# A change to a kernel

A Trainium2 kernel in raw Bass for eight cores. Each change is traced through the code before it is run; then its result is given, and at the end why.

## The inputs

From the reference program:

~~~python
kernel_name = 'mk_sandwich_d1_jaxref_2048_ff61f4'
~~~

The reference program's inputs, by name, type and shape, before any split over the cores:

~~~text
L0_attn_hidden_states: float32 [2, 4096, 2048]
L0_attn_wq: float32 [2048, 2048]
L0_attn_bq: float32 [2048]
L0_attn_wk: float32 [2048, 2048]
L0_attn_bk: float32 [2048]
L0_attn_wv: float32 [2048, 2048]
L0_attn_bv: float32 [2048]
L0_attn_wo: float32 [2048, 2048]
L0_attn_bo: float32 [2048]
L0_ffn_W1: float32 [8192, 2048]
L0_ffn_W2: float32 [2048, 8192]
L0_ffn_W3: float32 [8192, 2048]
~~~

## The kernel

This version passes the check below. Parts that the changes do not touch are left out, as marked.

~~~python
import numpy as np
import ml_dtypes
import contextlib
import concourse.bass as bass
import concourse.mybir as mybir
from concourse.bass_utils import run_bass_kernel_spmd
F32 = mybir.dt.float32
BF16 = mybir.dt.bfloat16
AF = mybir.ActivationFunctionType
ALU = mybir.AluOpType
bfloat16 = ml_dtypes.bfloat16
N_CORES = 8
D = 2048
HF = 8192
NH = 16
DH = 128
SB = 4096
SP = 1024
# ... lines 19 to 34 left out
NF = 32
# ... lines 36 to 40 left out
def butterfly_plan():
    plan, waiting, done = [], [], {}
    for w in range(NF + 8):
        f = w - 2
        if 0 <= f < NF:
# ... lines 46 to 52 left out
        if w >= NF + 1:
# ... lines 54 to 56 left out
def build_program():
    nc = bass.Bass("TRN2", target_bir_lowering=False)
    x_all = nc.dram_tensor("x_all", [SB, D], F32, kind="ExternalInput").ap()
# ... lines 60 to 63 left out
    w13 = nc.dram_tensor("w13", [NF, 128, 8192], F32, kind="ExternalInput").ap()
    w2b = nc.dram_tensor("w2b", [16, 128, 8192], F32, kind="ExternalInput").ap()
    bcols = nc.dram_tensor("bcols", [128, 48], F32, kind="ExternalInput").ap()
    brow = nc.dram_tensor("brow", [1, D], F32, kind="ExternalInput").ap()
    consts = nc.dram_tensor("consts", [128, 256], BF16, kind="ExternalInput").ap()
    out = nc.dram_tensor("out", [SP, D], F32, kind="ExternalOutput").ap()
# ... lines 70 to 72 left out
    kd = nc.dram_tensor("kd", [NH, 128, 3072], BF16).ap()
    vd = nc.dram_tensor("vd", [NH, 128, SB], BF16).ap()
    rsd = nc.dram_tensor("rsd", [NH, SP], F32).ap()
    yd = nc.dram_tensor("yd", [SP, D], F32).ap()
    hd = nc.dram_tensor("hd", [64, 128, SP], BF16).ap()
    od = nc.dram_tensor("od", [SP, D], F32).ap()
    sb_const = nc.alloc_sbuf_tensor("sb_const", [128, 8], F32)
    nc.const_aps.register(F32, 0.0, sb_const[:, 0:1])
    nc.const_aps.register(F32, EXP_SHIFT, sb_const[:, 1:2])
    nc.const_aps.register(F32, EPS, sb_const[:, 2:3])
    sb_ident = nc.alloc_sbuf_tensor("sb_ident", [128, 128], BF16)
    sb_h128 = nc.alloc_sbuf_tensor("sb_h128", [128, 128], BF16)
    sb_bcol = nc.alloc_sbuf_tensor("sb_bcol", [128, 48], F32)
# ... lines 86 to 91 stand in the diff
    XB = [at(f"XB{i}", 16 * SP, BF16, 32 * i) for i in range(2)]
    T = at("T", 3 * 4096, BF16, 64)
    raw = [at(f"raw{i}", 8192, BF16, 88 + 16 * i) for i in range(2)]
    Sw = [at(f"Sw{i}", 8192, BF16, 120 + 16 * i) for i in range(2)]
    xf = [at(f"xf{i}", D, F32, 152 + 8 * i) for i in range(2)] + [at(f"xe{i}", D, F32, 32 + 8 * i) for i in range(4)]
    xn = [at(f"xn{i}", D, BF16, 168 + 4 * i) for i in range(2)]
    stg = [at(f"stg{i}", 4096, BF16, 176 + 8 * i) for i in range(2)]
    sc = [[at(f"sc{z}{i}", 512, F32, 192 + 6 * z + 2 * i) for i in range(3)] for z in range(2)]
    attnT = at("attnT", NH * SP, BF16, 0)
# ... lines 101 to 105 left out
    QT = [at(f"QT{i}", SP, BF16, 164 + 2 * i) for i in range(4)]
    K0 = [at(f"K0{i}", SP, BF16, (172, 174, 112, 114)[i]) for i in range(4)]
    VB = [at(f"VB{i}", SB, BF16, 176 + 8 * i) for i in range(2)]
    P = [at(f"P{i}", SP, BF16, 104 + 2 * i) for i in range(4)]
    R = [at(f"R{i}", SP, BF16, 136 + 2 * i) for i in range(7)]
    rinvb = at("rinvb", SP, F32, 198)
    Oun = [at("Oun0", SP, F32, 116), at("Oun1", SP, F32, 202)]
    Wo = at("Wo", 4 * 8192, BF16, 32)
    bo = at("bo", D, F32, 96)
# ... lines 115 to 123 stand in the diff
    hp = [at(f"hp{i}", 512, BF16, 88 + i) for i in range(4)]
    HADDR = [92 + 2 * i for i in range(6)] + [160 + 2 * i for i in range(22)]
    hslot = [at(f"hs{i}", SP, BF16, a) for i, a in enumerate(HADDR)]
    draw = [at("draw0", 8192, BF16, 32), at("draw1", 8192, BF16, 16)]
    comb = [at("comb0", 8192, BF16, 0), at("comb1", 8192, BF16, 48)] * 7 + [None, at("comb2", 8192, BF16, 104)]
    comb[14] = comb[0]
    dstg = [at(f"dstg{i}", 512, F32, 84 + 2 * i) for i in range(4)]
    hre = [at(f"hre{i}", SP, BF16, 104 + 2 * i) for i in range(28)] + [at(f"hrx{i}", SP, BF16, 64 + 2 * i) for i in range(10)]
    sb_dst = at("sb_dst", 192, F32, 82)
    ROWS = (32, 16, 120, 48)
    ob = [at(f"ob{i}", D, F32, a) for i, a in enumerate(ROWS)]
    yb = [at(f"yb{i}", D, F32, a + 8) for i, a in enumerate(ROWS)]
# ... lines 136 to 138 left out
    WEAVE = ([("P1", (2 * k, 2 * k + 1)) for k in range(4)] + [("P2", (2 * k, 2 * k + 1)) for k in range(4)]
             + [("P6", (2 * k, 2 * k + 1)) for k in range(4)] + [("P7", (0, 1)), ("P7", (2, 3))]
             + [("P5", (2 * k, 2 * k + 1)) for k in range(4)] + [("P7", (4, 5)), ("P7", (6, 7))]
             + [("P3", (2 * k, 2 * k + 1)) for k in range(4)] + [("P4", (k,)) for k in range(8)])
    JOINS = ("P6", "P5", "P3", "P4")
    def weight_part(p, rw, sw, kj, w, off):
        if p in ("P1", "P2", "P4"):
            q = {"P1": 0, "P2": 1, "P4": 3}[p]
            return rw[:, off + q * 8 * w + kj * w:off + q * 8 * w + (kj + 1) * w]
        i = {"P5": 0, "P6": 1, "P7": 2, "P3": 3}[p]
        return sw[:, off + i * 8 * w + kj * w:off + i * 8 * w + (kj + 1) * w]
    def token_part(p, xb, t, kj, c0, n):
        if p in ("P5", "P6", "P4"):
            o = {"P5": 0, "P6": 1, "P4": 2}[p] * 4096 + kj * 512 + c0
            return t[:, o:o + n]
        half, far = {"P1": (0, 0), "P2": (1, 0), "P3": (1, 1), "P7": (0, 1)}[p]
        o = (half * 8 + kj) * SP + far * 512 + c0
# ... lines 156 to 161 left out
    for w in range(NF + 2):
# ... lines 163 to 175 left out
        if w < NF:
# ... lines 177 to 200 left out
    def sem(name):
        return stack.enter_context(nc.semaphore(name))
    with stack:
# ... lines 204 to 237 left out
        s_tree = sem("s_tree")
        s_rs = sem("s_rs")
        s_rc = sem("s_rc")
        s_rst = sem("s_rst")
        s_rb = sem("s_rb")
        s_oe = sem("s_oe")
        s_oa = sem("s_oa")
        s_nrm = sem("s_nrm")
# ... lines 246 to 256 stand in the diff
        s_ytp = sem("s_ytp")
# ... lines 258 to 263 stand in the diff
        s_us = sem("s_us")
        s_ua = sem("s_ua")
        s_uh = sem("s_uh")
        s_hm = sem("s_hm")
        s_he = sem("s_he")
        s_bf = sem("s_bf")
        s_hst = [sem(f"s_hst{i}") for i in range(4)]
        s_hr = [sem(f"s_hr{i}") for i in range(4)]
# ... lines 272 to 281 left out
        s_y2 = sem("s_y2")
        s_fin = sem("s_fin")
# ... lines 284 to 286 left out
        def x_row(m):
            return GROUP[m // 8] * SP + (m % 8) * 128
# ... lines 289 to 300 left out
        ws_total = [16 * sum(1 for z in range(c + 1) if z % 2 == c % 2 and ((CHUNKS[z][0] == 0 and CHUNKS[z][1] == "k") or (CHUNKS[z][0] == 1 and CHUNKS[z][1] == "v"))) for c in range(NC)]
        def keeps(c):
            n, kind, i = CHUNKS[c]
            return (n == 0 and kind == "k") or (n == 1 and kind == "v")
        def raw_free(e, c):
            if c >= 2:
                chunk_done(e, c - 2)
                if ws_total[c - 2]:
# ... lines 309 to 314 stand in the diff
            @block.gpsimd
            def _(e):
                e.dma_start(out=raw[1][:, :], in_=wvb[0]).then_inc(s_rawv, 16)
                for c, (n, kind, i) in enumerate(CHUNKS):
                    if c == 0:
                        e.wait_ge(s_x[5], 16)
                    if c == 1:
                        e.wait_ge(s_vp, 8)
# ... lines 323 to 325 left out
                    elif cast_load(c):
# ... lines 327 to 344 left out
                            e.dma_start(out=wo_bf[b // 2 - 1, :, z * 2048:(z + 1) * 2048],
                                        in_=wob[b // 2 - 1, :, z * 2048:(z + 1) * 2048]).then_inc(s_wc, 16)
                e.wait_ge(s_wc, 16 * 16)
                e.wait_ge(s_pj, 7 * NB)
                e.dma_start(out=bo[:, :], in_=brow[0:1, :].partition_broadcast(128)).then_inc(s_bo, 16)
                for c in range(4):
                    for z in range(4):
# ... lines 352 to 363 stand in the diff
                    elif u == 1:
                        e.wait_ge(s_um, FM * 32)
                    else:
                        e.wait_ge(s_cb, 8 * (u - 1))
                    e.dma_start(out=draw[u % 2][:, :], in_=w2b[ch * 4 + g]).then_inc(s_dr[u % 2], 16)
                for r in range(8):
                    e.wait_ge(s_fin, r + 1)
# ... lines 371 to 374 left out
            def _(e):
# ... lines 376 to 378 left out
                def load_x(m):
# ... lines 380 to 382 left out
                    e.dma_start(out=xf[xbuf[m]][:, :], in_=x_all[r:r + 128, :]).then_inc(s_x[xbuf[m]], 16)
# ... lines 384 to 386 left out
                e.dma_start(out=vd[0:4, :, 0:SP].rearrange("h p k -> p h k"),
                            in_=stg[1].ap().rearrange("p (h k) -> p h k", h=4)).then_inc(s_stv, 16)
                norms = {1: [0], 2: [1], 3: [2], 4: [3, 4], 5: [5, 6], 6: [7]}
                for c, (n, kind, i) in enumerate(CHUNKS):
# ... lines 391 to 402 left out
                    if kind != "qk":
                        e.wait_ge(s_ev, EV * (LAST[c] + 1))
                        e.wait_ge(s_cp, CP * (LAST[c] + 1))
                        if kind == "k":
                            e.dma_start(out=kd[4 * i:4 * i + 4, :, n * SP:(n + 1) * SP].rearrange("h p k -> p h k"),
                                        in_=stg[c % 2].ap().rearrange("p (h k) -> p h k", h=4)).then_inc(s_st[c % 2], 16)
                        else:
                            e.dma_start(out=vd[4 * i:4 * i + 4, :, n * SP:(n + 1) * SP].rearrange("h p k -> p h k"),
                                        in_=stg[c % 2].ap().rearrange("p (h k) -> p h k", h=4)).then_inc(s_st[c % 2], 16)
                    z = c + 2
                    if z < NC and not cast_load(z):
# ... lines 414 to 418 left out
                        elif zkind == "v":
# ... lines 420 to 438 left out
                def inverse(h):
# ... lines 440 to 442 left out
                    if h > 0:
                        e.wait_ge(s_nrm, h)
                    e.dma_start(out=rinvb[:, :], in_=rsd[h:h + 1, :].partition_broadcast(128)).then_inc(s_rb, 16)
                load_k(1)
                for h in range(1, NH):
                    if h + 1 < NH:
                        e.wait_ge(s_sc, TAU * (h - 1) + 24)
                        e.dma_start(out=km[(h + 1) % 2][:, :], in_=kd[h + 1]).then_inc(s_km[(h + 1) % 2], 16)
                        e.wait_ge(s_pv, TAU * h)
                        e.dma_start(out=VB[(h + 1) % 2][:, :], in_=vd[h + 1]).then_inc(s_vb[(h + 1) % 2], 16)
                    if h % 2 == 0 and h + 1 < NB:
                        load_k(h + 1)
                    inverse(h - 1)
                inverse(NH - 1)
# ... lines 457 to 467 stand in the diff
                for k, ((q, s), slot, n) in enumerate(stores):
                    if k >= 4:
                        hst_done(e, k - 4)
                    e.wait_ge(s_bf, n)
                    e.dma_start(out=hd[q * 16 + s], in_=hslot[slot][:, :]).then_inc(s_hst[k % 4], 16)
                for k in range(NS - 4, NS):
                    hst_done(e, k)
                for k, ((q, s), kind, i) in enumerate(reloads):
                    if kind == "re":
                        e.wait_ge(s_um, FM * NF)
                        e.wait_ge(s_uh, 4 * NF)
                        e.wait_ge(s_us, 4 * NF)
# ... lines 480 to 493 left out
                for r in range(8):
                    if r == 0:
                        e.wait_ge(s_cb, 8 * 15)
                    elif r == 1:
                        e.wait_ge(s_cb, 8 * 16)
                    elif r == 2:
                        e.wait_ge(s_dk, 11)
                    elif r >= 4:
                        e.wait_ge(s_out[r % 4], 16)
                    e.dma_start(out=ob[r % 4][:, 0:1536], in_=od[r * 128:(r + 1) * 128, 0:1536]).then_inc(s_ol[r % 4], 16)
                    e.dma_start(out=yb[r % 4][:, :], in_=yd[r * 128:(r + 1) * 128, :]).then_inc(s_yl[r % 4], 16)
            @block.tensor
            def _(e):
                def transposes(m, src, s_done, s_free):
                    for jb in range(4):
                        if m > 0:
                            e.wait_ge(s_free, 4 * (m - 1) + jb + 1)
                        for u in range(4):
                            j = 4 * jb + u
                            last = e.matmul(bank(4 + jb)[:, u * 128:(u + 1) * 128], src[:, j * 128:(j + 1) * 128],
                                            sb_ident[:, :], start=(u == 0), stop=(u == 3))
                        last.then_inc(s_done, 1)
# ... lines 516 to 519 left out
                def plain_values(m):
# ... lines 521 to 524 left out
                    for j in range(16):
                        last = e.matmul(bank(m % 4).rearrange("p (f n) -> p f n", f=2),
                                        XB[0][:, j * SP + m * 128:j * SP + (m + 1) * 128], w[:, j], start=(j == 0), stop=(j == 15))
# ... lines 528 to 535 left out
                for d, (c, part) in enumerate(DUOS):
                    n, kind, i = CHUNKS[c]
                    xb, z = XB[n % 2], c % 2
                    def product(p, which, b):
                        for kj in range(8):
                            if kind == "v":
                                c0 = (2 * part + which) * 128
                                left = token_part(p, xb, T, kj, c0, 128)
# ... lines 544 to 569 left out
                    for w in range(2):
                        e.wait_ge(s_cp, CP * d + 1 + w)
                        product("P6", w, 2 * w)
# ... lines 573 to 612 left out
                def woven(b, t):
                    p, steps = WEAVE[t]
                    if steps[0] == 0:
# ... lines 616 to 622 left out
                        elif p == "P2":
                            if b > 0:
                                e.wait_ge(s_be, 3 * b)
                        elif p == "P6":
                            e.wait_ge(s_bS, 4 * b + 2)
                            e.wait_ge(s_bc, 4 * b + 1)
                        elif p == "P7":
# ... lines 630 to 633 left out
                        elif p == "P5":
                            e.wait_ge(s_bc, 4 * b + 2)
                        elif p == "P3":
# ... lines 637 to 640 left out
                    if b % 2 == 0:
                        rw, sw = qraw[min(b, 1)], qS[min(b, 1)]
                    else:
                        rw, sw = kraw, kS
                    dst = bank(7 if p in ("P2", "P7", "P4") else 6)
                    for kj in steps:
                        last = e.matmul(dst, weight_part(p, rw, sw, kj, 128, 0), token_part(p, XB[1], T, kj, 0, 512),
# ... lines 648 to 679 left out
                for m in range(NH * TAU):
                    h, t = divmod(m, TAU)
                    if m + 1 < NH * TAU:
                        scores(m + 1)
                    if h < NB:
                        woven(h, t)
                    if t == 10 and h >= 1:
                        row_sums(h - 1)
                    if m >= 1:
                        values(m - 1)
# ... lines 690 to 696 stand in the diff
                                        Wo[:, c * 8192 + k * 512:c * 8192 + (k + 1) * 512], start=(k == 0), stop=(k == NH - 1))
                    return last
                for i in range(8):
                    if i == 0:
                        e.wait_ge(s_nrm, NH - 1)
                        for c in range(4):
                            if c == 2:
                                row_sums(NH - 1)
                            e.wait_ge(s_wo[c], 16 * 4)
                            output_part(0, c, range(NH - 1))
                        e.wait_ge(s_nrm, NH)
                        for c in range(4):
                            output_part(0, c, [NH - 1]).then_inc(s_om, 1)
                        e.wait_ge(s_oe, NH)
                        e.wait_ge(s_oa, NH)
# ... lines 712 to 728 stand in the diff
                            left = rw[:, which * 4096 + q * 1024 + kj * 128:which * 4096 + q * 1024 + (kj + 1) * 128]
                        else:
                            q = {"P5": 0, "P6": 1, "P3": 2}[p]
                            left = sw[:, which * 3072 + q * 1024 + kj * 128:which * 3072 + q * 1024 + (kj + 1) * 128]
                        last = e.matmul(bank(b), left, token_part(p, YB, YT, kj, 0, 512),
                                        start=(p in ("P1", "P2", "P7") and kj == 0), stop=(kj == 7),
                                            skip_group_check=p in JOINS)
                    last.then_inc(s_um, 1)
                def hadamard(f):
                    for k in range(4):
                        e.wait_ge(s_uh, 4 * f + (1, 3, 4, 2)[k])
                        if f > 0:
# ... lines 741 to 766 stand in the diff
                    for w in range(2):
                        e.wait_ge(s_uc, 6 * f + 3 + w)
# ... lines 769 to 774 stand in the diff
                    for w in range(2):
                        e.wait_ge(s_ua, 6 * f + 3 + w)
                        up_product(f, "P4", w, 2 * w + 1)
                hadamard(NF - 1)
                e.wait_ge(s_us, 4 * NF)
                e.wait_ge(s_uh, 4 * NF)
                e.wait_ge(s_he, 4 * NF)
                seen = set()
                def term(u, j, q, r, first, last):
                    g = UNITS[u][1]
                    tile = (q, 4 * g + j)
                    if tile not in seen:
                        seen.add(tile)
# ... lines 788 to 805 left out
                for u in range(2, 14):
                    ch, g = UNITS[u]
                    e.wait_ge(s_cb, 8 * (u + 1))
                    if u % 4 == 3 or u in (4, 8):
                        for r in range(8):
# ... lines 811 to 817 left out
                            elif r == 7:
# ... lines 819 to 835 left out
            def _(e):
                def root(m):
                    b = (m % 2) * 32
                    e.wait_ge(s_var, m + 1)
                    e.activation(sb_st[:, b + 26:b + 27], sb_st[:, b + 25:b + 26], AF.Sqrt, bias=EPS).then_inc(s_std, 1)
                def columns(dst, jb, i):
                    return dst.ap().rearrange("p (j t) -> p j t", t=SP)[:, 4 * jb:4 * jb + 4, i * 128:(i + 1) * 128]
# ... lines 843 to 859 left out
                for d, (c, part) in enumerate(DUOS):
# ... lines 861 to 882 left out
                    elif c == 1 and d == FIRST[c]:
                        e.wait_ge(s_stv, 16)
                    for w in range(2):
                        e.wait_ge(s_mm, PM * d + 10 + w + 1)
                        if kind == "k":
                            h = 4 * i + 2 * w
                            e.activation(stg[c % 2][:, 2 * w * SP + 512:2 * w * SP + 1024], bank(2 * w), AF.Identity,
                                         bias=sb_bcol[:, 16 + h:17 + h]).then_inc(s_cp, 1)
                        elif kind == "v":
# ... lines 892 to 894 left out
                        else:
                            dst = (QT if w == 0 else K0)[0]
                            e.activation(dst[:, 512:1024], bank(2 * w), AF.Identity,
                                         bias=sb_bcol[:, 16 * w:16 * w + 1]).then_inc(s_cp, 1)
                for m in range(NH * TAU):
# ... lines 900 to 904 left out
                    e.activation(P[m % 4][:, :], ps[m % 2][:, :], AF.Exp, bias=EXP_SHIFT, scale=EXP_SCALE).then_inc(s_exp, 1)
                    if t == 1 and h >= 1:
                        e.wait_ge(s_pv, TAU * h)
                        if h >= 3:
                            e.wait_ge(s_nrm, h - 2)
# ... lines 910 to 918 left out
                    if h < NB and t == 25:
                        hd0 = 2 * (h // 2) + 2
                        dst, bc = (QT, 0) if h % 2 == 0 else (K0, 16)
                        e.wait_ge(s_pj, 7 * h + 6)
                        e.activation(dst[hd0 % 4][:, 512:1024], bank(6), AF.Identity,
                                     bias=sb_bcol[:, bc + hd0:bc + hd0 + 1]).then_inc(s_bc, 1)
                e.wait_ge(s_pv, TAU * NH)
                e.wait_ge(s_nrm, NH - 2)
                e.copy(Oun[(NH - 1) % 2][:, 512:1024], bank(5)).then_inc(s_oa, 1)
# ... lines 928 to 945 stand in the diff
                    q, p = divmod(f, 8)
                    if f == 0:
                        for z in range(2):
                            e.wait_ge(s_yst[z], 16 * 4)
                    for k in range(4):
                        tile, far = divmod(k, 2)
                        slot, after = made[q, 2 * p + tile]
# ... lines 953 to 956 left out
                for f in range(NF):
                    def keep_up(which, j, p, b):
# ... lines 959 to 964 left out
                        e.copy(us[which][j][:, :], bank(b)).then_inc(s_uc, 1)
# ... lines 966 to 985 left out
                had_out(NF - 1)
# ... lines 987 to 991 left out
                        e.wait_ge(s_dbn, k - 3)
                    e.copy(dstg[k % 4][:, :], bank(r)).then_inc(s_de, 1)
                for r in range(8):
                    e.wait_ge(s_dm, 24 + r + 1)
                    if r >= 4:
                        e.wait_ge(s_out[r % 4], 16)
                    e.copy(ob[r % 4][:, 1536:2048], bank(r)).then_inc(s_de, 1)
# ... lines 999 to 1007 stand in the diff
                def ordered(inst):
                    inst.then_inc(s_dve, 1)
                    count[0] += 1
                    e.wait_ge(s_dve, count[0])
                def stats(m, src):
                    b = (m % 2) * 32
                    for i in range(4):
                        last = e.bn_stats(sb_st[:, b + i * 6:b + (i + 1) * 6], src[:, i * 512:(i + 1) * 512])
                    ordered(last)
                    e.bn_aggr(sb_st[:, b + 24:b + 26], sb_st[:, b:b + 24]).then_inc(s_var, 1)
                def inverse(m):
# ... lines 1019 to 1021 left out
                    ordered(e.reciprocal(sb_st[:, b + 27:b + 28], sb_st[:, b + 26:b + 27]))
                def shift(m):
                    b = (m % 2) * 32
                    return e.tensor_scalar(sb_st[:, b + 28:b + 29], sb_st[:, b + 24:b + 25], sb_st[:, b + 27:b + 28], -1.0, ALU.mult, ALU.mult)
# ... lines 1026 to 1032 left out
                def x_norm(m):
# ... lines 1034 to 1037 left out
                    e.tensor_scalar(xn[m % 2][:, :], xf[xbuf[m]][:, :], sb_st[:, b + 24:b + 25], sb_st[:, b + 27:b + 28],
                                    ALU.subtract, ALU.mult).then_inc(s_xn, 1)
                def weight_sums(c):
# ... lines 1041 to 1047 left out
                    e.tensor_tensor(s[:, :, 0, :], a[:, :, 2, :], a[:, :, 3, :], ALU.add).then_inc(s_S, 1)
                    e.wait_ge(s_S, 4 * c + 1)
                    e.tensor_tensor(s[:, :, 1, :], s[:, :, 0, :], a[:, :, 0, :], ALU.subtract).then_inc(s_S, 1)
                    e.tensor_tensor(s[:, :, 2, :], a[:, :, 0, :], a[:, :, 2, :], ALU.subtract).then_inc(s_S, 1)
                    e.wait_ge(s_S, 4 * c + 2)
                    e.tensor_tensor(s[:, :, 3, :], a[:, :, 1, :], s[:, :, 1, :], ALU.subtract).then_inc(s_S, 1)
                def token_sums(xb, t, c0, n, s_sum, base):
                    b3 = xb.ap().rearrange("p (j t) -> p j t", t=SP)
                    t3 = t.ap().rearrange("p (q j t) -> p q j t", q=3, t=512)
                    b11, b12 = b3[:, 0:8, c0:c0 + n], b3[:, 0:8, 512 + c0:512 + c0 + n]
                    b21, b22 = b3[:, 8:16, c0:c0 + n], b3[:, 8:16, 512 + c0:512 + c0 + n]
                    t1, t2, t4 = (t3[:, q, :, c0:c0 + n] for q in range(3))
                    e.tensor_tensor(t1, b12, b11, ALU.subtract).then_inc(s_sum, 1)
                    e.wait_ge(s_sum, base + 1)
                    e.tensor_tensor(t2, b22, t1, ALU.subtract).then_inc(s_sum, 1)
                    e.tensor_tensor(b12, b22, b12, ALU.subtract).then_inc(s_sum, 1)
                    e.wait_ge(s_sum, base + 2)
                    e.tensor_tensor(t4, b21, t2, ALU.subtract).then_inc(s_sum, 1)
# ... lines 1066 to 1071 left out
                for d, (c, part) in enumerate(DUOS):
                    n, kind, i = CHUNKS[c]
                    width = 256 if kind == "v" else 512
                    if c == POS[n] and d == FIRST[c]:
# ... lines 1076 to 1080 left out
                        token_sums(XB[n % 2], T, 0, 512, s_T, 4 * n)
                    def total(which, j, p):
# ... lines 1083 to 1086 left out
                        if kind == "v":
                            h0, t = (0, 2 * part + which) if j == 0 else (2, 2 * part + which + (4 if j == 1 else 0))
                            dst = stg[c % 2].ap().rearrange("p (h t k) -> p h t k", h=4, k=128)[:, h0:h0 + 2, t, :]
                            e.tensor_tensor(dst, src.rearrange("p (h k) -> p h k", k=128), kept.rearrange("p (h k) -> p h k", k=128),
                                            ALU.add).then_inc(s_ev, 1)
                            return
                        second, far = (j > 0), (512 if j == 1 else 0)
                        if kind == "k":
                            h = 4 * i + 2 * which + second
                            dst = stg[c % 2][:, (2 * which + second) * SP + far:(2 * which + second) * SP + far + 512]
                            bias = sb_bcol[:, 16 + h:17 + h]
                        else:
                            dst = (QT if which == 0 else K0)[second][:, far:far + 512]
                            bias = sb_bcol[:, 16 * which + second:16 * which + second + 1]
                        e.scalar_tensor_tensor(dst, src, bias, kept, ALU.add, ALU.add).then_inc(s_ev, 1)
                    if c >= 2 and kind != "qk" and d == FIRST[c]:
                        store_done(e, c - 2)
                    elif c == 1 and d == FIRST[c]:
# ... lines 1105 to 1120 left out
                def block_sums(b):
                    if b % 2 == 0:
                        rw, sw = qraw[min(b, 1)], qS[min(b, 1)]
                        e.wait_ge(s_rq, 16 * (b // 2 + 1))
                    else:
                        rw, sw = kraw, kS
# ... lines 1127 to 1129 left out
                    a, s = rw.ap().rearrange("p (q n) -> p q n", q=4), sw.ap().rearrange("p (q n) -> p q n", q=4)
                    e.tensor_tensor(s[:, 0, :], a[:, 2, :], a[:, 3, :], ALU.add).then_inc(s_bS, 1)
                    e.wait_ge(s_bS, 4 * b + 1)
                    e.tensor_tensor(s[:, 1, :], s[:, 0, :], a[:, 0, :], ALU.subtract).then_inc(s_bS, 1)
                    e.tensor_tensor(s[:, 2, :], a[:, 0, :], a[:, 2, :], ALU.subtract).then_inc(s_bS, 1)
                    e.wait_ge(s_bS, 4 * b + 2)
                    e.tensor_tensor(s[:, 3, :], a[:, 1, :], s[:, 1, :], ALU.subtract).then_inc(s_bS, 1)
                def block_total(b, j):
# ... lines 1138 to 1142 left out
                    e.scalar_tensor_tensor(dst[hd0 % 4][:, far:far + 512], bank(7), sb_bcol[:, bc + hd0:bc + hd0 + 1],
                                           sc[0][(0, 2, 1)[j]][:, :], ALU.add, ALU.add).then_inc(s_be, 1)
                def out_half(h):
                    e.wait_ge(s_pv, TAU * (h + 1))
                    if h >= 2:
                        e.wait_ge(s_nrm, h - 1)
                    e.tensor_copy(Oun[h % 2][:, 0:512], bank(4)).then_inc(s_oe, 1)
                def normalise(h):
# ... lines 1151 to 1153 left out
                    ordered(e.tensor_tensor(Oun[h % 2][:, :], Oun[h % 2][:, :], rinvb[:, :], ALU.mult))
                    e.tensor_scalar_add(attnT[:, h * SP:(h + 1) * SP], Oun[h % 2][:, :], sb_bcol[:, 32 + h:33 + h]).then_inc(s_nrm, 1)
# ... lines 1156 to 1163 left out
                for h in range(NH):
                    f0, f1 = R[2 * (h % 2)], R[2 * (h % 2) + 1]
                    ra, rb, rd = R[4], R[5], R[6]
                    def pair(dst, i):
# ... lines 1168 to 1170 left out
                        e.tensor_tensor(dst[:, :], P[m % 4][:, :], P[(m + 1) % 4][:, :], ALU.add).then_inc(s_pair, 1)
                    def fold(dst, src):
                        e.wait_ge(s_pair, pairs_done)
                        e.wait_ge(s_tree, tree[0])
                        e.tensor_tensor(dst[:, :], dst[:, :], src[:, :], ALU.add).then_inc(s_tree, 1)
                        tree[0] += 1
                    for i in range(16):
# ... lines 1178 to 1185 left out
                        elif i % 8 == 3:
                            fold(ra, rb)
                            fold(f, ra)
                        elif i % 8 == 5:
                            fold(ra, rb)
                        elif i % 8 == 7:
# ... lines 1192 to 1199 left out
                            block_total(h, 0)
                        if i == 4 and h >= 1:
                            recip(h - 1)
                        if i == 8 and h + 1 < NB:
                            block_sums(h + 1)
                        if i == 10 and h < NB:
                            block_total(h, 1)
                        if i == 13 and h >= 1:
# ... lines 1208 to 1216 stand in the diff
                    b = (n1 % 2) * 32
                    a = ar[i % 2]
                    if i >= 2:
                        e.wait_ge(s_yst[i % 2], 16 * (i // 2))
                        e.wait_ge(s_yn, i - 1)
                    for c in range(4):
                        e.wait_ge(s_om, 4 * i + c + 1)
                        e.tensor_tensor(a[:, c * 512:(c + 1) * 512], bank(c), bo[:, c * 512:(c + 1) * 512], ALU.add).then_inc(s_oev, 1)
                        if c >= 1:
                            e.wait_ge(s_oev, 4 * i + c)
                            e.bn_stats(sb_st[:, b + (c - 1) * 6:b + c * 6], a[:, (c - 1) * 512:c * 512])
                    e.wait_ge(s_oev, 4 * i + 4)
# ... lines 1229 to 1256 stand in the diff
                    for sa, sb, sp, need, made_by in moves[w]:
                        e.wait_ge(s_he, 4 * made_by + 4)
                        if max(need, bf[0] - 2) > 0:
                            e.wait_ge(s_bf, max(need, bf[0] - 2))
                        a, b, t = hslot[sa][:, :], hslot[sb][:, :], hslot[sp][:, :]
                        e.tensor_tensor(t, a, b, ALU.subtract).then_inc(s_bf, 1)
                        e.tensor_tensor(a, a, b, ALU.add).then_inc(s_bf, 1)
                        bf[0] += 2
                def up_total(f, which, j, p):
                    e.wait_ge(s_um, FM * f + p + which + 1)
                    e.wait_ge(s_uc, 6 * f + (1, 5, 3)[j] + which)
                    kept = us[which][(0, 2, 1)[j]]
                    e.tensor_tensor(kept[:, :], bank(2 * which + 1), kept[:, :], ALU.add).then_inc(s_ua, 1)
                def gated(f, k, s_need, lin):
# ... lines 1271 to 1273 left out
                    e.tensor_tensor(hp[k][:, :], gt[k][:, :], lin, ALU.mult).then_inc(s_uh, 1)
                def combine(u):
                    rw, cm = draw[u % 2], comb[u]
                    e.wait_ge(s_dr[u % 2], 16 * (u // 2 + 1))
                    w = [rw[:, q * 2048:(q + 1) * 2048] for q in range(4)]
                    c = [cm[:, q * 2048:(q + 1) * 2048] for q in range(4)]
                    e.tensor_tensor(c[0], w[0], w[1], ALU.add).then_inc(s_cb, 1)
                    e.tensor_tensor(c[1], w[0], w[1], ALU.subtract).then_inc(s_cb, 1)
                    e.wait_ge(s_cb, 8 * u + 2)
                    e.tensor_tensor(w[0], w[2], w[3], ALU.add).then_inc(s_cb, 1)
                    e.tensor_tensor(w[1], w[2], w[3], ALU.subtract).then_inc(s_cb, 1)
                    e.wait_ge(s_cb, 8 * u + 3)
                    e.tensor_tensor(c[2], c[0], w[0], ALU.subtract).then_inc(s_cb, 1)
                    e.wait_ge(s_cb, 8 * u + 4)
                    e.tensor_tensor(c[3], c[1], w[1], ALU.subtract).then_inc(s_cb, 1)
                    e.wait_ge(s_cb, 8 * u + 5)
# ... lines 1290 to 1305 stand in the diff
                    for w in range(2):
                        up_total(f, w, 1, 6)
                    e.wait_ge(s_ua, 6 * f + 4)
                    gated(f, 0, 1, us[1][0][:, :])
                    gated(f, 3, 2, us[1][2][:, :])
                    e.wait_ge(s_um, FM * f + 12)
                    gated(f, 1, 3, bank(2))
                    for w in range(2):
# ... lines 1314 to 1326 left out
                butterflies(NF - 1)
                e.wait_ge(s_um, FM * NF)
                combine(1)
                butterflies(NF)
                butterflies(NF + 1)
# ... lines 1332 to 1335 left out
                    comb_free(u)
                    combine(u)
                for r in range(8):
                    m = 48 + r
                    b = (m % 2) * 32
                    o = ob[r % 4]
                    e.wait_ge(s_de, 24 + r + 1)
# ... lines 1343 to 1352 stand in the diff
    while M.shape[0] < n:
        M = np.block([[M, M], [M, -M]])
    return M
def kernel(L0_attn_hidden_states, L0_attn_wq, L0_attn_bq, L0_attn_wk,
           L0_attn_bk, L0_attn_wv, L0_attn_bv, L0_attn_wo, L0_attn_bo,
           L0_ffn_W1, L0_ffn_W2, L0_ffn_W3):
    x = np.asarray(L0_attn_hidden_states, dtype=np.float32)
    B, S, _ = x.shape
    def f32(a):
        return np.asarray(a, dtype=np.float32)
    def columns(a):
        return f32(a).reshape(NH, 128).T
    h128 = (_hadamard(128) / np.sqrt(HF)).astype(np.float32)
    wo = f32(L0_attn_wo).T.reshape(NH, 128, 4, 512).transpose(2, 1, 0, 3).reshape(4, 128, 8192)
    w2 = f32(L0_ffn_W2).T.reshape(4, 4, 4, 128, 4, 512).transpose(4, 1, 3, 0, 2, 5).reshape(16, 128, 8192)
    shared = {
        "wqb": pair_blocks(f32(L0_attn_wq), 128), "wkb": pair_blocks(f32(L0_attn_wk), 128),
        "wvb": pair_blocks(f32(L0_attn_wv), 256), "wob": np.ascontiguousarray(wo),
        "w13": np.concatenate([pair_blocks(f32(L0_ffn_W1), 128), pair_blocks(f32(L0_ffn_W3), 128)], axis=2),
        "w2b": np.ascontiguousarray(w2),
        "bcols": np.ascontiguousarray(np.concatenate([columns(L0_attn_bq), columns(L0_attn_bk), columns(L0_attn_bv)], axis=1)),
        "brow": np.ascontiguousarray(f32(L0_attn_bo).reshape(1, D)),
# ... lines 1375 to 1377 left out
    xr = x.reshape(-1, D)
    in_maps = []
    for core in range(N_CORES):
        xb = xr[(core // 4) * SB:(core // 4 + 1) * SB]
        q = core % 4
        x_perm = np.concatenate([xb[q * SP:(q + 1) * SP]] + [xb[g * SP:(g + 1) * SP] for g in range(4) if g != q], axis=0)
        in_maps.append({"x_all": np.ascontiguousarray(x_perm), **shared})
    res = run_bass_kernel_spmd(nc, in_maps, core_ids=list(range(N_CORES)))
    parts = [np.asarray(res.results[i]["out"]) for i in range(N_CORES)]
    return np.concatenate(parts, axis=0).reshape(B, S, D).astype(np.float32)
~~~

## The check

Each version is built for the chip and then run in the instruction-level simulator with its race detector on. The run must end, and the outputs must be finite and agree with the reference within bounds. A version can fail by a data race, a semaphore race, a deadlock, NaN or inf, wrong values, a read of memory that it has not written, or a refusal by the build. The simulator fills memory that was never written with NaN and refuses most reads of bytes that still belong to an earlier tile. The race detector takes semaphore waits and drains, with what follows from them, as order. Queue order serves between TensorE's matmuls and transposes, except in the row-tile case below; on another engine it does not order a compute instruction's write after an earlier compute instruction's read, whatever the distance. It also counts as data races, when nothing orders them, two engines on one PSUM bank and 32-partition quadrant, reads included; two matmuls from different row tiles of one tiling mode into one bank and quadrant; and two Pool instructions in which different Q7 cores both read or both write the same 16 partitions, the cores being counted from each operand's start partition. A wait on an engine's compute instruction covers its earlier compute instructions. Most reads of SBUF or PSUM bytes last written under another tensor's name are refused, padding included.

## Change 1, to the kernel above

~~~diff
--- before.py
+++ after.py
@@ -86,6 +86,7 @@
     sb_ones = nc.alloc_sbuf_tensor("sb_ones", [128, 2], BF16)
     sb_st = nc.alloc_sbuf_tensor("sb_st", [128, 64], F32)
     sb_rc = nc.alloc_sbuf_tensor("sb_rc", [128, 16], F32)
+    sb_sh = nc.alloc_sbuf_tensor("sb_sh", [128, 8], F32)
     BASE = 17664
     def at(name, cols, dtype, off):
         return nc.alloc_sbuf_tensor_at(name, [128, cols], dtype, offset=BASE + int(off * KB))
@@ -115,9 +116,10 @@
     YB = at("YB", 16 * SP, BF16, 104)
     YT = at("YT", 3 * 4096, BF16, 136)
     ar = [at(f"ar{i}", D, F32, 160 + 8 * i) for i in range(2)]
-    xo = [at(f"xo{i}", D, F32, 176 + 8 * i) for i in range(2)]
-    yn = [at(f"yn{i}", D, BF16, 192 + 4 * i) for i in range(2)]
-    uraw = [at(f"uraw{i}", 8192, BF16, 16 * i) for i in range(3)]
+    xo = at("xo", D, F32, 176)
+    yn = at("yn", D, BF16, 184)
+    uring = [at(f"uraw{i}", 8192, BF16, 16 * i) for i in range(3)]
+    uraw = [at("ufirst", 8192, BF16, 190)] + [uring[f % 3] for f in range(1, NF)]
     uS = [at(f"uS{i}", 6144, BF16, 48 + 12 * i) for i in range(2)]
     us = [[at(f"us{z}{i}", 512, F32, 72 + 6 * z + 2 * i) for i in range(3)] for z in range(2)]
     gt = [at(f"gt{i}", 512, BF16, 84 + i) for i in range(4)]
@@ -246,11 +248,10 @@
         s_wc = sem("s_wc")
         s_wo = [sem(f"s_wo{i}") for i in range(4)]
         s_bo = sem("s_bo")
-        s_xo = [sem(f"s_xo{i}") for i in range(2)]
+        s_xo = sem("s_xo")
         s_om = sem("s_om")
         s_oev = sem("s_oev")
         s_nmr = sem("s_nmr")
-        s_xs = sem("s_xs")
         s_y = sem("s_y")
         s_yst = [sem(f"s_yst{i}") for i in range(2)]
         s_yn = sem("s_yn")
@@ -258,6 +259,7 @@
         s_ytev = sem("s_ytev")
         s_fT = sem("s_fT")
         s_ur = [sem(f"s_ur{i}") for i in range(3)]
+        s_uf = sem("s_uf")
         s_uS = sem("s_uS")
         s_um = sem("s_um")
         s_uc = sem("s_uc")
@@ -309,6 +311,11 @@
                     e.wait_ge(s_ws[c % 2], ws_total[c - 2])
         def store_done(e, c):
             e.wait_ge(s_st[c % 2], 16 * (c // 2 + 1))
+        def up_weights(e, f):
+            if f == 0:
+                e.wait_ge(s_uf, 16)
+            else:
+                e.wait_ge(s_ur[f % 3], 16 * ((f + 2) // 3))
         def hst_done(e, k):
             e.wait_ge(s_hst[k % 4], 16 * (k // 4 + 1))
         with nc.Block() as block:
@@ -352,12 +359,14 @@
                         e.wait_ge(s_sc, TAU * 14 + 4 * (4 * c + z))
                         e.dma_start(out=Wo[:, c * 8192 + z * 2048:c * 8192 + (z + 1) * 2048],
                                     in_=wo_bf[c, :, z * 2048:(z + 1) * 2048]).then_inc(s_wo[c], 16)
-                for f in range(NF):
-                    if f == 0:
+                e.wait_ge(s_nrm, NH)
+                e.dma_start(out=uraw[0][:, :], in_=w13[0]).then_inc(s_uf, 16)
+                for f in range(1, NF):
+                    if f == 1:
                         e.wait_ge(s_om, 32)
-                    elif f >= 3:
+                    elif f >= 4:
                         e.wait_ge(s_um, FM * (f - 2))
-                    e.dma_start(out=uraw[f % 3][:, :], in_=w13[f]).then_inc(s_ur[f % 3], 16)
+                    e.dma_start(out=uraw[f][:, :], in_=w13[f]).then_inc(s_ur[f % 3], 16)
                 for u, (ch, g) in enumerate(UNITS):
                     if u == 0:
                         e.wait_ge(s_um, FM * 30)
@@ -457,11 +466,10 @@
                 for i in range(8):
                     if i == 0:
                         e.wait_ge(s_pv, TAU * NH)
-                    if i >= 2:
-                        e.wait_ge(s_y, i - 1)
-                    e.dma_start(out=xo[i % 2][:, :], in_=x_all[i * 128:(i + 1) * 128, :]).then_inc(s_xo[i % 2], 16)
+                    else:
+                        e.wait_ge(s_y, i)
+                    e.dma_start(out=xo[:, :], in_=x_all[i * 128:(i + 1) * 128, :]).then_inc(s_xo, 16)
                     if i >= 1:
-                        e.wait_ge(s_y, i)
                         e.dma_start(out=yd[(i - 1) * 128:i * 128, :], in_=ar[(i - 1) % 2][:, :]).then_inc(s_yst[(i - 1) % 2], 16)
                 e.wait_ge(s_y, 8)
                 e.dma_start(out=yd[7 * 128:8 * 128, :], in_=ar[1][:, :]).then_inc(s_yst[1], 16)
@@ -690,7 +698,7 @@
                 values(NH * TAU - 1)
                 def y_transposes(i):
                     e.wait_ge(s_yn, i + 1)
-                    transposes(i, yn[i % 2], s_ytp, s_ytev)
+                    transposes(i, yn, s_ytp, s_ytev)
                 def output_part(i, c, heads):
                     for k in heads:
                         last = e.matmul(bank(c), attnT[:, k * SP + i * 128:k * SP + (i + 1) * 128],
@@ -712,17 +720,14 @@
                         e.wait_ge(s_rc, NH)
                     else:
                         for c in range(4):
-                            if c == 2 and i >= 2:
+                            if c == 1 and i >= 2:
                                 y_transposes(i - 2)
                             e.wait_ge(s_oev, 4 * (i - 1) + c + 1)
                             output_part(i, c, range(NH)).then_inc(s_om, 1)
                 y_transposes(6)
-                y_transposes(7)
-                e.wait_ge(s_oev, 32)
-                e.wait_ge(s_ytev, 16)
                 def up_product(f, p, which, b):
                     sw = uS[f % 2]
-                    rw = uraw[f % 3]
+                    rw = uraw[f]
                     for kj in range(8):
                         if p in ("P1", "P2", "P4", "P7"):
                             q = {"P1": 0, "P2": 1, "P7": 2, "P4": 3}[p]
@@ -741,26 +746,35 @@
                             e.wait_ge(s_he, 4 * (f - 1) + k + 1)
                         e.matmul(bank(4 + k), sb_h128[:, :], hp[k][:, :], start=True, stop=True).then_inc(s_hm, 1)
                 for f in range(NF):
-                    e.wait_ge(s_ur[f % 3], 16 * (f // 3 + 1))
+                    up_weights(e, f)
                     if f > 0:
                         e.wait_ge(s_us, 4 * (f - 1) + 3)
+                    else:
+                        e.wait_ge(s_ytev, 16)
+                        e.wait_ge(s_oev, 29)
                     up_product(f, "P1", 0, 0)
                     if f > 0:
                         e.wait_ge(s_uh, 4 * (f - 1) + 3)
+                    else:
+                        e.wait_ge(s_oev, 31)
                     up_product(f, "P1", 1, 2)
                     for w in range(2):
                         if f > 0:
                             e.wait_ge(s_ua, 6 * (f - 1) + 5 + w)
+                        else:
+                            e.wait_ge(s_oev, 30 + 2 * w)
                         up_product(f, "P2", w, 2 * w + 1)
-                    e.wait_ge(s_uS, 8 * f + 2)
+                    if f == 0:
+                        y_transposes(7)
+                        e.wait_ge(s_fT, 8)
+                    for w in range(2):
+                        e.wait_ge(s_uS, 8 * f + 2 * w + 2)
+                        e.wait_ge(s_uc, 6 * f + 1 + w)
+                        up_product(f, "P6", w, 2 * w)
                     if f == 0:
                         e.wait_ge(s_fT, 16)
                         e.wait_ge(s_ytev, 32)
-                    for w in range(2):
-                        e.wait_ge(s_uS, 8 * f + 4 * w + 2)
-                        e.wait_ge(s_uc, 6 * f + 1 + w)
-                        up_product(f, "P6", w, 2 * w)
-                    e.wait_ge(s_uS, 8 * f + 8)
+                    e.wait_ge(s_uS, 8 * f + 6)
                     for w in range(2):
                         e.wait_ge(s_ua, 6 * f + 1 + w)
                         up_product(f, "P7", w, 2 * w + 1)
@@ -769,6 +783,7 @@
                         up_product(f, "P5", w, 2 * w)
                     if f > 0:
                         hadamard(f - 1)
+                    e.wait_ge(s_uS, 8 * f + 8)
                     for w in range(2):
                         e.wait_ge(s_uc, 6 * f + 5 + w)
                         up_product(f, "P3", w, 2 * w)
@@ -928,18 +943,14 @@
                 for i in range(8):
                     n1, n2 = 32 + 2 * i, 33 + 2 * i
                     root(n1)
-                    e.wait_ge(s_xo[i % 2], 16 * (i // 2 + 1))
-                    e.wait_ge(s_nmr, 2 * i + 1)
-                    b = (n1 % 2) * 32
-                    e.activation(xo[i % 2][:, :], xo[i % 2][:, :], AF.Identity, bias=sb_st[:, b + 28:b + 29]).then_inc(s_xs, 1)
                     if i >= 1:
                         turned(i - 1, YB, i - 1, s_ytp, s_ytev)
                     root(n2)
-                    e.wait_ge(s_nmr, 2 * i + 2)
-                    if i >= 2:
-                        e.wait_ge(s_ytp, 4 * (i - 1))
+                    e.wait_ge(s_nmr, i + 1)
+                    if i >= 1:
+                        e.wait_ge(s_ytp, 4 * i)
                     b = (n2 % 2) * 32
-                    e.activation(yn[i % 2][:, :], ar[i % 2][:, :], AF.Identity, bias=sb_st[:, b + 28:b + 29],
+                    e.activation(yn[:, :], ar[i % 2][:, :], AF.Identity, bias=sb_st[:, b + 28:b + 29],
                                  scale=sb_st[:, b + 27:b + 28]).then_inc(s_yn, 1)
                 turned(7, YB, 7, s_ytp, s_ytev)
                 def had_out(f):
@@ -999,9 +1010,9 @@
                     m = 48 + r
                     root(m)
                     b = (m % 2) * 32
-                    e.wait_ge(s_nmr, 16 + r + 1)
+                    e.wait_ge(s_nmr, 8 + r + 1)
                     e.wait_ge(s_yl[r % 4], 16 * (r // 4 + 1))
-                    e.activation(yb[r % 4][:, :], yb[r % 4][:, :], AF.Identity, bias=sb_st[:, b + 28:b + 29]).then_inc(s_y2, 1)
+                    e.activation(yb[r % 4][:, :], yb[r % 4][:, :], AF.Identity, bias=sb_st[:, b + 28:b + 29], scale=-1.0).then_inc(s_y2, 1)
             @block.vector
             def _(e):
                 count = [0]
@@ -1208,9 +1219,24 @@
                             normalise(h - 1)
                 recip(NH - 1)
                 normalise(NH - 1)
-                def sums_of(i):
+                def y_quarters(i):
+                    c0 = (i - 4) * 128
+                    b3 = YB.ap().rearrange("p (j t) -> p j t", t=SP)
+                    t3 = YT.ap().rearrange("p (q j t) -> p q j t", q=3, t=512)
+                    b11, b12 = b3[:, 0:8, c0:c0 + 128], b3[:, 0:8, 512 + c0:640 + c0]
+                    b21, b22 = b3[:, 8:16, c0:c0 + 128], b3[:, 8:16, 512 + c0:640 + c0]
+                    return b11, b12, b21, b22, [t3[:, q, :, c0:c0 + 128] for q in range(3)]
+                def first_sums(i):
                     e.wait_ge(s_ytev, 4 * (i + 1))
-                    token_sums(YB, YT, (i - 4) * 128, 128, s_fT, 4 * (i - 4))
+                    b11, b12, b21, b22, t = y_quarters(i)
+                    e.tensor_tensor(t[0], b12, b11, ALU.subtract).then_inc(s_fT, 1)
+                    e.wait_ge(s_fT, 2 * (i - 4) + 1)
+                    e.tensor_tensor(t[1], b22, t[0], ALU.subtract).then_inc(s_fT, 1)
+                def last_sums(i):
+                    b11, b12, b21, b22, t = y_quarters(i)
+                    e.wait_ge(s_fT, 2 * (i - 4) + 2)
+                    e.tensor_tensor(b12, b22, b12, ALU.subtract).then_inc(s_fT, 1)
+                    e.tensor_tensor(t[2], b21, t[1], ALU.subtract).then_inc(s_fT, 1)
                 e.wait_ge(s_bo, 16)
                 for i in range(8):
                     n1, n2 = 32 + 2 * i, 33 + 2 * i
@@ -1229,28 +1255,36 @@
                     ordered(e.bn_stats(sb_st[:, b + 18:b + 24], a[:, 1536:2048]))
                     e.bn_aggr(sb_st[:, b + 24:b + 26], sb_st[:, b:b + 24]).then_inc(s_var, 1)
                     inverse(n1)
-                    shift(n1).then_inc(s_nmr, 1)
-                    e.wait_ge(s_xs, i + 1)
-                    e.scalar_tensor_tensor(a[:, :], a[:, :], sb_st[:, b + 27:b + 28], xo[i % 2][:, :], ALU.mult, ALU.add).then_inc(s_y, 1)
+                    e.wait_ge(s_xo, 16 * (i + 1))
+                    e.scalar_tensor_tensor(a[:, :], a[:, :], sb_st[:, b + 27:b + 28], xo[:, :], ALU.mult, ALU.add).then_inc(s_y, 1)
+                    e.tensor_scalar(sb_sh[:, i:i + 1], sb_st[:, b + 24:b + 25], sb_st[:, b + 27:b + 28], 1.0, ALU.mult, ALU.mult)
                     e.wait_ge(s_y, i + 1)
                     stats(n2, a)
                     inverse(n2)
                     shift(n2).then_inc(s_nmr, 1)
-                    if i >= 6:
-                        sums_of(i - 2)
-                def up_sums(f):
+                    if i == 6:
+                        first_sums(4)
+                def up_parts(f, w):
+                    a = uraw[f][:, w * 4096:(w + 1) * 4096].rearrange("p (q n) -> p q n", q=4)
+                    s = uS[f % 2][:, w * 3072:(w + 1) * 3072].rearrange("p (q n) -> p q n", q=3)
+                    return a, s
+                def first_parts(f):
                     if f >= 2:
                         e.wait_ge(s_um, FM * (f - 1))
-                    e.wait_ge(s_ur[f % 3], 16 * (f // 3 + 1))
-                    for w in range(2):
-                        a = uraw[f % 3][:, w * 4096:(w + 1) * 4096].rearrange("p (q n) -> p q n", q=4)
-                        s = uS[f % 2][:, w * 3072:(w + 1) * 3072].rearrange("p (q n) -> p q n", q=3)
-                        k = 8 * f + 4 * w
+                    up_weights(e, f)
+                    for w in range(2):
+                        a, s = up_parts(f, w)
                         e.tensor_tensor(s[:, 0, :], a[:, 2, :], a[:, 3, :], ALU.add).then_inc(s_uS, 1)
-                        e.wait_ge(s_uS, k + 1)
+                        e.wait_ge(s_uS, 8 * f + 2 * w + 1)
                         e.tensor_tensor(s[:, 1, :], s[:, 0, :], a[:, 0, :], ALU.subtract).then_inc(s_uS, 1)
+                def last_parts(f):
+                    for w in range(2):
+                        a, s = up_parts(f, w)
+                        e.wait_ge(s_uS, 8 * f + 2 * w + 2)
                         e.tensor_tensor(a[:, 2, :], a[:, 0, :], a[:, 2, :], ALU.subtract).then_inc(s_uS, 1)
-                        e.wait_ge(s_uS, k + 2)
+                    e.wait_ge(s_uS, 8 * f + 4)
+                    for w in range(2):
+                        a, s = up_parts(f, w)
                         e.tensor_tensor(s[:, 2, :], a[:, 1, :], s[:, 1, :], ALU.subtract).then_inc(s_uS, 1)
                 bf = [0]
                 def butterflies(w):
@@ -1290,16 +1324,21 @@
                     e.tensor_tensor(c[0], c[0], w[0], ALU.add).then_inc(s_cb, 1)
                     e.wait_ge(s_cb, 8 * u + 6)
                     e.tensor_tensor(c[1], c[1], w[1], ALU.add).then_inc(s_cb, 1)
-                sums_of(6)
-                up_sums(0)
-                sums_of(7)
+                first_sums(5)
+                first_sums(6)
+                first_parts(0)
+                first_sums(7)
+                for i in range(4, 8):
+                    last_sums(i)
+                last_parts(0)
                 for f in range(NF):
                     if f + 1 < NF:
                         butterflies(f)
                     for w in range(2):
                         up_total(f, w, 0, 2)
                     if f + 1 < NF:
-                        up_sums(f + 1)
+                        first_parts(f + 1)
+                        last_parts(f + 1)
                     else:
                         e.wait_ge(s_um, FM * (NF - 1))
                         combine(0)
@@ -1343,10 +1382,11 @@
                     ordered(e.bn_stats(sb_dst[:, r * 24 + 18:r * 24 + 24], o[:, 1536:2048]))
                     e.bn_aggr(sb_st[:, b + 24:b + 26], sb_dst[:, r * 24:r * 24 + 24]).then_inc(s_var, 1)
                     inverse(m)
-                    shift(m).then_inc(s_nmr, 1)
+                    e.tensor_scalar(sb_st[:, b + 28:b + 29], sb_st[:, b + 24:b + 25], sb_st[:, b + 27:b + 28], sb_sh[:, r:r + 1],
+                                    ALU.mult, ALU.add).then_inc(s_nmr, 1)
                     e.wait_ge(s_ol[r % 4], 16 * (r // 4 + 1))
                     e.wait_ge(s_y2, r + 1)
-                    e.scalar_tensor_tensor(o[:, :], o[:, :], sb_st[:, b + 27:b + 28], yb[r % 4][:, :], ALU.mult, ALU.add).then_inc(s_fin, 1)
+                    e.scalar_tensor_tensor(o[:, :], o[:, :], sb_st[:, b + 27:b + 28], yb[r % 4][:, :], ALU.mult, ALU.subtract).then_inc(s_fin, 1)
     return nc
 def _hadamard(n):
     M = np.array([[1.0]], dtype=np.float64)
~~~

### Trace

1. Hunks in order.
   - `sb_sh` [128,8] F32 is added below `BASE`.
   - `xo` becomes one buffer at 176–184 KB and `yn` one at 184–188. `ufirst` sits at 190–206 as `uraw[0]`; later `f` use `uring[f % 3]`.
   - `s_xo` becomes one semaphore, `s_xs` goes, `s_uf` comes, and `up_weights` is new.
   - Pool loads `uraw[0]` after `s_nrm` NH, and of the other loads f=1 and f=3 get new conditions.
   - SP waits `s_y` i before each `xo` load.
   - PE moves transposes to `c == 1`, spreads the start waits of f=0, moves `y_transposes(7)` after P2, and changes the `s_uS` counts.
   - ACT drops the shift on `xo`, counts `s_nmr` once per i, and guards the single `yn`. Its tail uses scale -1.
   - DVE splits token sums and weight sums into first and last halves, keeps mean*rstd in `sb_sh`, and changes the tail sign.

2. Space. The small tensors take 32+256+256+192+4+256+64 = 1060 bytes, and `sb_sh` adds 32. `BASE` is 17664, which is 1280 above the 16384 scratch. Padded to 32 bytes the sum is 1120, so it fits. `ufirst` ends at 17664 + 206*1024 = 228608, below 229376. Semaphores fall by one.

3. Does the early load into `ufirst` hit live bytes? 190–206 covers the end of `VB[1]` (184–192), `sc`, `rinvb` (198–202) and `Oun[1]` (202–206). The load stands behind `e.wait_ge(s_nrm, NH)`. The last `s_nrm` increment is on the `tensor_scalar_add` reading `Oun[1]` for h=15, after the ordered multiply that reads `rinvb`. `out_half(15)` on the same engine waits `s_pv` TAU*16, so the reads of `VB` have ended. Lines 101–105 are left out, but attention finishes before that count. Could Pool block PE? `row_sums(NH - 1)` needs only `s_wo`, whose DMAs Pool issues before this wait. No cycle.

4. Who reuses 190–204 afterwards? `hslot` does, at 160+2i. ACT's first writes follow `hadamard(0)`, which PE issues in f=1 after all f=0 products. PE matmuls complete in program order, as the Trainium skill states under the tensor engine. DVE's accesses to `ufirst` end with `s_uS` 8, awaited before P3. Ordered, then.

5. Ring. f=1 waits `s_om` 32, and slots 16–32, 32–48 and 0–16 (f=1,2,3) hold `attnT` and `Wo`, no longer read. f=4 reuses f=1's slot after `s_um` FM*2, which covers f=0 and f=1; f=31 waits FM*29, covering f=28. Counts `(f + 2) // 3` give 1,1,1,2 for f=1..4 and 11 for f=31, matching the DMAs on each semaphore. `draw[0]` still lies over slot 2 (last user f=29, FM*30), and `draw[1]` over slot 1 (f=31, FM*32).

6. `first_parts(0)` writes `uS[0]` at 48–60, inside `Wo`, and `s_uf` says nothing about `Wo`. Is a reader still active? DVE itself waited `s_om` 4*7+3+1 = 32 in the i=7 loop, so every output matmul is done.

7. Single `xo`. Load i waits `s_y` i, incremented by the op that read load i-1, so there is neither overwriting nor two DMAs in flight on `s_xo`. DVE waits 16*(i+1). Load 0 waits `s_pv` TAU*NH over `VB[0]`.

8. Single `yn`. Activation i waits `s_ytp` 4*i, meaning transposes i-1 are finished. Cycle check at i=3: ACT's `turned(2)` needs PE transposes(2), reached in PE's iteration 4 after `s_oev` 13. That is DVE's first add of iteration 3, which needs only `s_om` 13, `s_yst` and `s_yn` 2. At i=7, `turned(6)` needs `y_transposes(6)`, placed before the up loop with `s_yn` 7 already given. This progresses.

9. Start of f=0. P1 and P2 read tokens 0–511 in both halves: blocks 0–3, `s_ytev` 16. Banks 0, 2, 1, 3 wait `s_oev` 29, 31, 30, 32, which are exactly the i=7 evacuations of those banks. Removing the old wait of 32 therefore leaves no bank uncovered. `last_sums` writes only tokens 512 and up; `last_parts` writes only raw quarter 2. P1 and P2 read neither.

10. `y_transposes(7)` needs `s_yn` 8 and `turned(6)`. ACT reaches `turned(7)` without an up product. DVE: `first_sums(5)` waits 24, `first_sums(6)` 28, `first_parts(0)` `s_uf`, `first_sums(7)` 32. PE then waits `s_fT` 8, which is four pairs. The four `last_sums` bring 16 before P7, P5, P3 and P4. No engine waits on itself.

11. Inside the sums: t[1] waits for t[0]. `last_sums(i)` waits 2(i-4)+2, covering t[0]'s read of `b12` and the write of t[1]. At i=7 that is 8, met.

12. Weight counts per f: s0,s1 for w=0 give 1,2; w=1 gives 3,4; the quarter-2 rewrites give 5,6; s2 gives 7,8. P6 needs s1 and waits 2w+2. P7 needs the rewritten quarter and waits 6. P5's s0 is done by 3. P3's s2 waits 8. The rewrite of quarter 2 waits past its reader s0, and s2 waits 4 for s1.

13. Arithmetic. y is now short by mean*rstd per row. `stats(n2)` absorbs a per-row constant, so `yn` is unchanged. In the tail, yb becomes -yb + mean2*rstd2 + sh, and o*rstd2 minus that is o*rstd2 + yb - mean2*rstd2 - sh, as before. Row block r equals i. Operands are fp32 [P,1] pointers from partition 0, legal.

14. `sb_sh` is written by DVE after the ordered reciprocal. The wait inside `stats(n2)` that follows covers it, as well as its reads of `sb_st` before the next `bn_aggr`. ACT's dropped `s_nmr` wait protected column 28 for n1, no longer written. Its n2 reads are covered by the later `s_std` wait. Tail counts 8+r+1 match eight earlier increments.

15. Weighing: no fault was found. The riskiest new access is the DMA into `ufirst` over attention buffers, closed by `e.wait_ge(s_nrm, NH)`; next come the f=0 products, closed by `s_oev` 29–32 and `s_ytev` 16. The left-out lines of `normalise` and `had_out` leave some doubt. The forecast is a pass.

Verdict before the run: it passes the check (chance of passing: 90 in 100).

### Result

The version passed the check. It also gave the right result on a Trainium2 chip.

## Why change 1 passed

A near version failed with a data race:

~~~text
RaceCondition: Single-core race (core 0)
READ(YT_102) without proper synchronization with prior op WRITE(YT_102) which is DVE instruction #1420, but this READ is only synchronized with DVE instructions through #1419.
Prior Instruction I-28501 : DVE TensorTensor out=[dt.bfloat16@YT_102_set+4480:[[12288, 128], [512, 8], [1, 128]]] in=[dt.bfloat16@YB_101_set+9088:[[16384, 128], [1024, 8], [1, 128]], dt.bfloat16@YT_102_set+384:[[12288, 128], [512, 8], [1, 128]]] op=AluOpType.subtract  update:S[s_fT]++1
[cut]
~~~

From that version to this one:

~~~diff
--- before.py
+++ after.py
@@ -1235,4 +1235,5 @@
                 def last_sums(i):
                     b11, b12, b21, b22, t = y_quarters(i)
+                    e.wait_ge(s_fT, 2 * (i - 4) + 2)
                     e.tensor_tensor(b12, b22, b12, ALU.subtract).then_inc(s_fT, 1)
                     e.tensor_tensor(t[2], b21, t[1], ALU.subtract).then_inc(s_fT, 1)
~~~

For `YB` the change splits the work of `token_sums` into `first_sums` and `last_sums`. In the old order a wait on `base + 2` stood just before the op that read `t2`. After the split, `t[2] = b21 - t[1]` lies in another function, far from the write of `t[1]`. The line that keeps it ordered is `e.wait_ge(s_fT, 2 * (i - 4) + 2)`.

The near version lacked that line. Its message names the write at offset 4480 of YT, which is 4096 + 384: `t[1]` with `c0` = 384, so i = 7. The reader is cut, but is likely the `t[2]` op of `last_sums(7)`, since PE waits `s_fT` 8 before P6 reads `t[1]`.

Only i = 7 was exposed. `first_sums(5)`, `(6)` and `(7)` wait 3, 5 and 7, which cover the pairs of i = 4, 5 and 6. On DVE nothing waited for count 8, the `t[1]` write of i = 7. That fits "only synchronized with DVE instructions through #1419", one short of #1420. With the line, `last_sums(7)` waits exactly 8.

The rule comes from the check, which takes semaphore waits as order; the Trainium skill's VectorE page also says that the DRAIN makes no same-engine read-after-write safe. That page found one intervening op enough on trn2, and seven stand between here; no run of the near version on a chip is shown.

The trace in hindsight. The forecast was right. Step 11 decided it: "At i=7 that is 8, met" is the wait that the near version lacked.

False words:
- Step 1, "before each `xo` load": load 0 waits `s_pv`.
- Step 3, "needs only `s_wo`": `e.wait_ge(s_nrm, NH - 1)` also stands before `row_sums(NH - 1)` on PE. That count does not depend on Pool's new wait for NH.
- Step 9, "writes only tokens 512 and up": `last_sums` also writes `t[2]` in YT. "writes only raw quarter 2": `last_parts` also writes `s[:, 2, :]`. P1 and P2 read neither.
- Step 10, "No engine waits on itself": DVE waits on its own `s_fT`.
- Step 13, "short by mean*rstd": y exceeds the old value by that, since a subtraction was dropped. The tail algebra is right.

Step 3 on `row_sums` and step 4 on the `hslot` writers rested on left-out lines; the pass removes the doubt about `normalise` and `had_out` for the check.

To carry over. When a chain of in-place vector sums is split into two passes over blocks, check the last block separately: the earlier blocks' writes may be covered by later blocks' waits, while the last block's final write needs a wait that covers it, or an explicit drain, before the second pass reads it.
